# A change to a kernel

A Trainium2 kernel in Tile. Each change is traced through the code before it is run; then its result is given, and at the end why.

## The inputs

From the reference program:

~~~python
kernel_name = 'mk_decoder_postln_d1_seqx_r4_ea8e71'
~~~

The reference program's inputs, by name, type and shape:

~~~text
x: float32 [32, 256, 256]
ctx_1024: float32 [32, 256, 256]
mask_Bx1x1xS2_ik0: int32 [32, 1, 1, 256]
L0_attn_wq: float32 [256, 256]
L0_attn_wk: float32 [256, 256]
L0_attn_wv: float32 [256, 256]
L0_xattn_Wq: float32 [256, 256]
L0_xattn_bq: float32 [256]
L0_xattn_Wk: float32 [256, 256]
L0_xattn_bk: float32 [256]
L0_xattn_Wv: float32 [256, 256]
L0_xattn_bv: float32 [256]
L0_xattn_Wo: float32 [256, 256]
L0_xattn_bo: float32 [256]
L0_ffn_router_w: float32 [256, 8]
L0_ffn_router_b: float32 [8]
L0_ffn_w1: float32 [8, 256, 1024]
L0_ffn_b1: float32 [8, 1024]
L0_ffn_w2: float32 [8, 1024, 256]
L0_ffn_b2: float32 [8, 256]
~~~

## The kernel

This version passes the check below.

~~~python
from contextlib import ExitStack
import heapq
import numpy as np
import concourse.bass as bass
import concourse.tile as tile
from concourse import mybir
from concourse.masks import make_identity
F32 = mybir.dt.float32
F16 = mybir.dt.float16
I32 = mybir.dt.int32
U32 = mybir.dt.uint32
AF = mybir.ActivationFunctionType
ALU = mybir.AluOpType
AX = mybir.AxisListType
PSUM = bass.MemoryType.PSUM
DRAM = bass.MemoryType.DRAM
MANUAL = {mybir.EngineType.PE}
WS = 64.0
MS = 256.0
MSC = 64.0
EPS = 1e-5
MASKC = (61024.0, 61024.0, 22.3125)
QC = 32768.0
E = 8
D = 256
HID = 1024
NH = 16
ROW = 272
BIGID = 1 << 20
class Timeline:
    def __init__(self):
        self.heap, self.n = [], 0
    def add(self, time, gen):
        heapq.heappush(self.heap, (time, self.n, gen))
        self.n += 1
    def run(self):
        while self.heap:
            time, _, gen = heapq.heappop(self.heap)
            try:
                self.add(time + next(gen), gen)
            except StopIteration:
                pass
def decoder(tc, t, NB, CAP):
    nc = tc.nc
    ctx = ExitStack()
    NTOK = NB * 256
    ST = CAP // 128
    dram = ctx.enter_context(tc.tile_pool(name="dram", bufs=1, space=DRAM))
    const = ctx.enter_context(tc.tile_pool(name="const", bufs=1))
    buf = dram.tile([E * CAP, ROW], F32, name="buf")
    yb = dram.tile([NTOK, D], F32, name="yb")
    ident = const.tile([128, 128], F32, name="ident")
    make_identity(nc, ident)
    cst = const.tile([128, 128], F16, name="utri")
    nc.sync.dma_start(out=cst, in_=t["utri"])
    ones16 = const.tile([128, 128], F16, name="ones16")
    nc.vector.memset(ones16, 1.0)
    ropeC = const.tile([128, 2, 16], F32, name="ropeC")
    nc.sync.dma_start(out=ropeC, in_=t["ropec"])
    ropeS = const.tile([128, 2, 16], F32, name="ropeS")
    nc.sync.dma_start(out=ropeS, in_=t["ropes"])
    iota8 = const.tile([128, 8], F32, name="iota8")
    nc.sync.dma_start(out=iota8, in_=t["iota8"].partition_broadcast(128))
    ioslot = const.tile([128, 8], F32, name="ioslot")
    nc.vector.tensor_scalar(ioslot, iota8, float(CAP), None, ALU.mult)
    iotok = const.tile([128, 2], F32, name="iotok")
    nc.sync.dma_start(out=iotok, in_=t["iotok"])
    mhalf = const.tile([128, 2], F32, name="mhalf")
    nc.gpsimd.memset(mhalf, -0.5)
    cmask = const.tile([128, NH, 3], F32, name="cmask")
    for i, v in enumerate(MASKC):
        nc.gpsimd.memset(cmask[:, :, i], v)
    zrow = const.tile([128, ROW], F32, name="zrow")
    nc.gpsimd.memset(zrow, 0.0)
    nc.gpsimd.memset(zrow[:, 264:265].bitcast(I32), BIGID)
    for e in range(E):
        nc.scalar.dma_start(
            out=buf[e * CAP:(e + 1) * CAP, :].rearrange("(a p) c -> p a c", p=128),
            in_=zrow.unsqueeze(1).to_broadcast([128, ST, ROW]),
        )
    att = ExitStack()
    selfp = att.enter_context(tc.tile_pool(name="selfp", bufs=1))
    inp = att.enter_context(tc.tile_pool(name="inp", bufs=2))
    wp = att.enter_context(tc.tile_pool(name="attw", bufs=1))
    whi = wp.tile([128, 2, 1792], F16, name="whi")
    wlo = wp.tile([128, 2, 1792], F16, name="wlo")
    with tc.tile_pool(name="wst", bufs=1) as wst:
        for a, b in ((0, 512), (512, 768), (768, 1280), (1280, 1792)):
            wf = wst.tile([128, 2, b - a], F32, name=f"wf{a}")
            nc.sync.dma_start(out=wf, in_=t["wall"][:, :, a:b])
            nc.scalar.activation(whi[:, :, a:b], wf, AF.Copy, scale=WS)
            nc.vector.scalar_tensor_tensor(
                wlo[:, :, a:b], wf, WS, whi[:, :, a:b], ALU.mult, ALU.subtract)
    WQK, WV, WCQ, WCKV, WCO = (0, 512), (512, 768), (768, 1024), (1024, 1536), (1536, 1792)
    rw_hi = wp.tile([128, 2, 8], F16, name="rw_hi")
    rw_lo = wp.tile([128, 2, 8], F16, name="rw_lo")
    rwf = wp.tile([128, 2, 8], F32, name="rwf")
    nc.sync.dma_start(out=rwf, in_=t["rw"])
    nc.scalar.activation(rw_hi, rwf, AF.Copy, scale=MS)
    nc.vector.scalar_tensor_tensor(rw_lo, rwf, MS, rw_hi, ALU.mult, ALU.subtract)
    biases = wp.tile([128, 1024], F32, name="biases")
    nc.scalar.dma_start(out=biases, in_=t["bias"].partition_broadcast(128))
    bq, bk, bv, bo = (biases[:, i * 256:(i + 1) * 256] for i in range(4))
    rb = wp.tile([128, 8], F32, name="rb")
    nc.scalar.dma_start(out=rb, in_=t["rb"].partition_broadcast(128))
    mki = wp.tile([128, 2, NB], I32, name="mki")
    nc.sync.dma_start(out=mki, in_=t["mask"])
    mkf = wp.tile([128, 2, NB], F32, name="mkf")
    nc.vector.tensor_scalar(mkf, mki, 0, None, ALU.not_equal)
    mk16 = wp.tile([128, 2, NB], F16, name="mk16")
    nc.vector.tensor_copy(mk16, mkf)
    anyv = wp.tile([128, NB], F32, name="anyv")
    anys = wp.tile([128, NB], F32, name="anys")
    mka = wp.tile([128, 2, NB], F32, name="mka")
    with tc.tile_pool(name="pmask", bufs=1, space=PSUM) as pmk:
        cnt = pmk.tile([128, NB], F32, name="cnt")
        for j in range(2):
            nc.tensor.matmul(cnt, ones16, mk16[:, j, :], start=j == 0, stop=j == 1)
        nc.vector.tensor_scalar(anyv, cnt, 1.0, None, ALU.min)
    nc.vector.tensor_scalar(anys, anyv, 1.0 / WS, None, ALU.mult)
    nc.vector.tensor_tensor(mka, mkf, anyv.unsqueeze(1).to_broadcast([128, 2, NB]), ALU.subtract)
    qn, kn, vag = {}, {}, {}
    for kind, pool in (("s", selfp), ("c", wp)):
        for s in range(2):
            q = pool.tile([128, 2, 2, 8, 64], F16, name=f"qn_{kind}{s}")
            qf = q.rearrange("p a t h d -> p (a t h) d")
            nc.vector.memset(qf[:, :, 48:64], 0.0)
            nc.vector.memset(qf[:, :, 48:51], QC)
            qn[kind, s] = q
            v = pool.tile([128, 2, NH, 32], F32, name=f"vag_{kind}{s}")
            nc.gpsimd.memset(v[:, :, :, 16:32], 1.0)
            vag[kind, s] = v
        k = pool.tile([128, 2, NH, 64], F16, name=f"kn_{kind}")
        nc.vector.memset(k[:, :, :, 48:64], 0.0)
        nc.vector.memset(k[:, :, :, 51:53], MSC)
        kn[kind] = k
    NRACC = 3
    racc = [wp.tile([128, 8], F16, name=f"racc{i}") for i in range(NRACC)]
    nc.vector.memset(racc[0], 0.0)
    stk = att.enter_context(tc.tile_pool(name="stk", bufs=2))
    one = att.enter_context(tc.tile_pool(name="one", bufs=1))
    ptp = att.enter_context(tc.tile_pool(name="ptp", bufs=8))
    wrk = att.enter_context(tc.tile_pool(name="wrk", bufs=2))
    sml = att.enter_context(tc.tile_pool(name="sml", bufs=4))
    pS = att.enter_context(tc.tile_pool(name="pS", bufs=2, space=PSUM))
    pT = att.enter_context(tc.tile_pool(name="pT", bufs=2, space=PSUM))
    pA = att.enter_context(tc.tile_pool(name="pA", bufs=1, space=PSUM))
    pM = att.enter_context(tc.tile_pool(name="pM", bufs=1, space=PSUM))
    state = {}
    flat = lambda a: a.rearrange("p h d -> p (h d)")
    tok = lambda tt: slice(tt * 128, tt * 128 + 128)
    def dep(a, b):
        tc.add_manual_dep(
            a.ins, b.ins.name, mybir.DependencyInfo(
                mybir.DependencyClass.NoSync, mybir.DependencyReason.DATA), reason="order")
    def proj(ps, hi, lo, cols):
        a, b = cols
        k = 0
        for c in range(2):
            for st, w in ((hi(c), whi), (hi(c), wlo), (lo(c), whi)):
                nc.tensor.matmul(ps, st, w[:, c, a:b], start=k == 0, stop=k == 5)
                k += 1
    def load_split(src, tag):
        f = inp.tile([128, 2, 256], F32, name=f"{tag}f")
        nc.sync.dma_start(out=f, in_=src)
        h = inp.tile([128, 2, 256], F16, name=f"{tag}h")
        nc.scalar.copy(h, f)
        l = inp.tile([128, 2, 256], F16, name=f"{tag}l")
        nc.gpsimd.tensor_tensor(l, f, h, ALU.subtract)
        return h, l
    def put(dst, slots, r):
        v = dst[:, :, :, 0:48].rearrange("p a h (s d) -> p a h s d", d=16)
        his, lo = slots
        nc.scalar.copy(
            v[:, :, :, his, :],
            r.rearrange("p (a h o d) -> p a h o d", a=2, o=1, d=16).to_broadcast([128, 2, 8, 2, 16]))
        nc.gpsimd.tensor_tensor(
            v[:, :, :, lo, :], r.rearrange("p (a h d) -> p a h d", a=2, d=16), v[:, :, :, 0, :],
            ALU.subtract)
    def put_q(q, tt, r):
        put(q[:, :, tt], (slice(0, 2), 2), r)
    def put_k(k, tt, r):
        put(k[:, tt].rearrange("p (a h) d -> p a h d", a=2), (slice(0, 3, 2), 1), r)
    def tr_q(dst, q):
        nc.sync.dma_start_transpose(
            out=dst.rearrange("p a t j k -> p (a t j) k"), in_=q.rearrange("p a t h d -> p (a t h d)"))
    def tr_k(dst, k):
        nc.sync.dma_start_transpose(
            out=dst.rearrange("p t j k -> p (t j) k"), in_=k.rearrange("p t h d -> p (t h d)"))
    def stacks(kind, b):
        state["st", kind, b] = (
            stk.tile([128, 2, 8, 128], F16, name=f"k_{kind}"),
            stk.tile([128, 2, 2, 4, 128], F16, name=f"q_{kind}"),
            one.tile([128, 2, 2, 4, 128], F16, name=f"qm_{kind}"))
        return state["st", kind, b]
    def self_prep(b):
        h, l = load_split(t["xT"][:, b], "xs")
        xn = wrk.tile([128, 2, 256], F32, name="xn")
        nc.sync.dma_start(out=xn, in_=t["xn"][b])
        state["x", b] = xn
        ks, qs, _ = stacks("s", b)
        v, q, k = vag["s", b % 2], qn["s", b % 2], kn["s"]
        yield PREP[0]
        for tt in range(2):
            ts = tok(tt)
            ps = pM.tile([128, 512], F32, name="pm")
            proj(ps, lambda c: h[:, c, ts], lambda c: l[:, c, ts], WQK)
            p3 = ps.rearrange("p (h d) -> p h d", d=16)
            cb = ropeC[:, tt, :].unsqueeze(1).to_broadcast([128, 32, 16])
            sb = ropeS[:, tt, :].unsqueeze(1).to_broadcast([128, 32, 16])
            t1 = wrk.tile([128, 512], F32, name="t1")
            t2 = wrk.tile([128, 512], F32, name="t2")
            nc.vector.tensor_tensor(t1.rearrange("p (h d) -> p h d", d=16), p3, cb, ALU.mult)
            nc.vector.tensor_tensor(t2.rearrange("p (h d) -> p h d", d=16), p3, sb, ALU.mult)
            r = wrk.tile([128, 512], F32, name="r")
            two = lambda a: a.rearrange("p (a w) -> p a w", w=2)
            nc.gpsimd.tensor_tensor(two(r), two(t1), two(t2)[:, :, ::-1], ALU.add)
            put_q(q, tt, r[:, 0:256])
            put_k(k, tt, r[:, 256:512])
            if tt == 1:
                tr_q(qs, q)
                tr_k(ks, k)
            yield PREP[1 + tt]
        for tt in range(2):
            ts = tok(tt)
            pv = pM.tile([128, 512], F32, name="pm")
            proj(pv[:, 0:256], lambda c: h[:, c, ts], lambda c: l[:, c, ts], WV)
            nc.scalar.activation(
                v[:, tt, :, 0:16], pv[:, 0:256].rearrange("p (h d) -> p h d", d=16),
                AF.Copy, scale=1.0 / WS)
            yield PREP[3 + tt]
    def cross_kv(b):
        h, l = load_split(t["cT"][:, b], "xc")
        ks, _, _ = stacks("c", b)
        v, k = vag["c", b % 2], kn["c"]
        yield KV[0]
        for tt in range(2):
            ts = tok(tt)
            ps = pM.tile([128, 512], F32, name="pm")
            proj(ps, lambda c: h[:, c, ts], lambda c: l[:, c, ts], WCKV)
            r = wrk.tile([128, 256], F32, name="rk")
            nc.vector.scalar_tensor_tensor(r, ps[:, 0:256], 1.0 / WS, bk, ALU.mult, ALU.add)
            nc.vector.scalar_tensor_tensor(
                v[:, tt, :, 0:16], ps[:, 256:512].rearrange("p (h d) -> p h d", d=16), 1.0 / WS,
                bv.rearrange("p (h d) -> p h d", d=16), ALU.mult, ALU.add)
            nc.gpsimd.tensor_scalar(k[:, tt, :, 48:51], cmask, mka[:, tt, b:b + 1], None, ALU.mult)
            put_k(k, tt, r)
            if tt == 1:
                tr_k(ks, k)
            yield KV[1]
    def smax(kind, b):
        ks, qs, qm = state["st", kind, b]
        q = qn[kind, b % 2]
        mx = sml.tile([128, 2, NH], F32, name="mx")
        for J in range(4):
            for tt in range(2):
                ts = tok(tt)
                ps = pS.tile([128, 2, 2, 256], F32, name="ps")
                for j in range(2):
                    for p in range(2):
                        rows = slice(64 * p, 64 * p + 51)
                        nc.tensor.matmul(
                            ps[:, p, j, :], qs[rows, J // 2, tt, 2 * (J % 2) + j, :],
                            ks[rows, :, 2 * J + j, :],
                            start=True, stop=True)
                nc.vector.tensor_reduce(
                    mx[:, tt, 4 * J:4 * J + 4].rearrange("p (j w) -> p w j", w=2), ps, AX.X, ALU.max)
                yield SSTEP
            if J % 2 == 1:
                a = J // 2
                mh = mx[:, :, 8 * a:8 * a + 8]
                hi = q[:, a, :, :, 51]
                nc.vector.tensor_scalar(hi, mh, -1.0 / MSC, None, ALU.mult)
                nc.vector.scalar_tensor_tensor(
                    q[:, a, :, :, 52], mh, -1.0 / MSC, hi, ALU.mult, ALU.subtract)
                nc.sync.dma_start_transpose(
                    out=qm[:, a].rearrange("p t j k -> p (t j) k"),
                    in_=q[:, a].rearrange("p t h d -> p (t h d)"))
    def expav(kind, b):
        ks, _, qm = state["st", kind, b]
        v = vag[kind, b % 2]
        oT = one.tile([128, 4, 256], F32, name=f"oT_{kind}")
        state["oT", kind, b] = oT
        pts = {}
        pav = None
        def av(g, kk):
            nonlocal pav
            if g % 2 == 0 and kk == 0:
                pav = pA.tile([128, 2, 256], F32, name="pav")
            for i in range(4):
                hd = 4 * g + i
                nc.tensor.matmul(
                    pav[32 * i:32 * i + 32, g % 2, :], v[:, kk, hd, :], pts[hd][:, kk, :],
                    start=kk == 0, stop=kk == 1, tile_position=(0, 32 * i))
            if g % 2 == 1 and kk == 1:
                nc.scalar.copy(oT[:, g - 1:g + 1, :], pav)
        for j in range(8):
            ps = [pT.tile([128, 2, 256], F32, name="pt") for _ in range(2)]
            for half in range(2):
                for p in range(2):
                    rows = slice(64 * p, 64 * p + 53)
                    nc.tensor.matmul(
                        ps[p][:, half, :], ks[rows, half, j, :], qm[rows, j // 4, :, j % 4, :],
                        start=True, stop=True)
            for p in range(2):
                pt = ptp.tile([128, 2, 256], F32, name="ptsb")
                nc.scalar.activation(pt, ps[p], AF.Exp, scale=0.25)
                pts[2 * j + p] = pt
            yield 1.0
            if j >= 2:
                av(j // 2 - 1, j % 2)
            yield 1.0
        yield 1.0
        av(3, 0)
        yield 0.5
        av(3, 1)
    def out_natural(kind, b, tt):
        oT = state["oT", kind, b]
        ps = pM.tile([128, 512], F32, name="pm")
        for g in range(4):
            nc.tensor.transpose(ps[:, g * 128:(g + 1) * 128], oT[:, g, tok(tt)], ident)
        p3 = ps.rearrange("p (h d) -> p h d", d=32)
        rc = sml.tile([128, NH], F32, name="rc")
        nc.vector.reciprocal(rc, p3[:, :, 16])
        o = wrk.tile([128, 256], F32, name=f"on_{kind}")
        nc.vector.tensor_tensor(
            o.rearrange("p (h d) -> p h d", d=16), p3[:, :, 0:16],
            rc.unsqueeze(2).to_broadcast([128, NH, 16]), ALU.mult)
        return o
    def norm(y, x):
        s6 = sml.tile([128, 6], F32, name="s6")
        nc.vector.bn_stats(s6, y)
        mv = sml.tile([128, 2], F32, name="mv")
        nc.vector.bn_aggr(mv, s6)
        rs = sml.tile([128, 2], F32, name="rs")
        nc.gpsimd.tensor_scalar(rs[:, 0:1], mv[:, 1:2], EPS, None, ALU.add)
        nc.gpsimd.tensor_tensor(rs[:, 0:1], rs[:, 0:1], mhalf[:, 0:1], ALU.pow)
        nc.vector.scalar_tensor_tensor(rs[:, 1:2], mv[:, 0:1], -1.0, rs[:, 0:1], ALU.mult, ALU.mult)
        nc.scalar.activation(x, y, AF.Identity, bias=rs[:, 1:2], scale=rs[:, 0:1])
    def split(x, hl):
        nc.vector.tensor_copy(hl[:, 0:256], x)
        nc.gpsimd.tensor_tensor(hl[:, 256:512], x, hl[:, 0:256], ALU.subtract)
    def tr_x(hl, name):
        w = one.tile([128, 2, 4, 128], F16, name=name)
        nc.sync.dma_start_transpose(
            out=w.rearrange("p t c k -> p (t c) k"), in_=hl.rearrange("p t c -> p (t c)"))
        return w
    def self_fin(b):
        xn = state.pop(("x", b))
        x1b = wrk.tile([128, 2, 256], F32, name="x1b")
        state["x1b", b] = x1b
        bqa = wrk.tile([128, 256], F32, name="bqa")
        nc.vector.tensor_scalar(bqa, bq, anyv[:, b:b + 1], None, ALU.mult)
        hl = one.tile([128, 2, 512], F16, name="x1hl")
        for tt in range(2):
            o = out_natural("s", b, tt)
            y = wrk.tile([128, 256], F32, name="y1")
            nc.gpsimd.tensor_tensor(y, o, xn[:, tt, :], ALU.add)
            x1 = wrk.tile([128, 256], F32, name="x1")
            norm(y, x1)
            split(x1, hl[:, tt])
            nc.gpsimd.tensor_tensor(x1b[:, tt, :], x1, bo, ALU.add)
            if tt == 1:
                xT = tr_x(hl, "x1T")
            yield FIN[tt]
        _, qs, _ = state["st", "c", b]
        q = qn["c", b % 2]
        for tt in range(2):
            ps = pM.tile([128, 512], F32, name="pm")
            proj(ps[:, 0:256], lambda c: xT[:, tt, c, :], lambda c: xT[:, tt, 2 + c, :], WCQ)
            r = wrk.tile([128, 256], F32, name="rq")
            nc.vector.scalar_tensor_tensor(
                r, ps[:, 0:256], anys[:, b:b + 1], bqa, ALU.mult, ALU.add)
            put_q(q, tt, r)
            if tt == 1:
                tr_q(qs, q)
            yield FIN[2 + tt]
    def cross_fin(b):
        x1b = state.pop(("x1b", b))
        hl = one.tile([128, 2, 512], F16, name="ohl")
        for tt in range(2):
            o = out_natural("c", b, tt)
            split(o, hl[:, tt])
            if tt == 1:
                oTr = tr_x(hl, "oTr")
            yield FINC[tt]
        row = wrk.tile([128, 2, ROW], F32, name="row")
        x2 = wrk.tile([128, 2, 256], F32, name="x2")
        hl = row[:, :, 0:256].bitcast(F16)
        for tt in range(2):
            ps = pM.tile([128, 512], F32, name="pm")
            proj(ps[:, 0:256], lambda c: oTr[:, tt, c, :], lambda c: oTr[:, tt, 2 + c, :], WCO)
            y = wrk.tile([128, 256], F32, name="y2")
            nc.vector.scalar_tensor_tensor(
                y, ps[:, 0:256], 1.0 / WS, x1b[:, tt, :], ALU.mult, ALU.add)
            norm(y, x2[:, tt, :])
            split(x2[:, tt, :], hl[:, tt])
            if tt == 1:
                xT = one.tile([128, 2, 4, 128], F16, name="x2T")
                for u in range(2):
                    nc.sync.dma_start_transpose(out=xT[:, u], in_=hl[:, u])
            yield FINC[2 + tt]
        nc.sync.dma_start(
            out=yb[b * 256:(b + 1) * 256, :].rearrange("(a p) c -> p a c", p=128), in_=x2)
        pr = pM.tile([128, 512], F32, name="pm")
        lg = pr[:, 0:16].rearrange("p (t e) -> p t e", e=8)
        for tt in range(2):
            k = 0
            for c in range(2):
                for st, w in ((c, rw_hi), (c, rw_lo), (2 + c, rw_hi)):
                    nc.tensor.matmul(
                        lg[:, tt, :], xT[:, tt, st, :], w[:, c, :], start=k == 0, stop=k == 5)
                    k += 1
        l = sml.tile([128, 2, 8], F32, name="l")
        nc.vector.scalar_tensor_tensor(
            l, lg, 1.0 / MS, rb.unsqueeze(1).to_broadcast([128, 2, 8]), ALU.mult, ALU.add)
        m = sml.tile([128, 2], F32, name="m")
        nc.vector.tensor_reduce(m, l, AX.X, ALU.max)
        nc.vector.tensor_tensor(l, l, m.unsqueeze(2).to_broadcast([128, 2, 8]), ALU.subtract)
        ex = sml.tile([128, 2, 8], F32, name="ex")
        nc.scalar.activation(ex, l, AF.Exp)
        s = sml.tile([128, 2], F32, name="s")
        nc.vector.tensor_reduce(s, ex, AX.X, ALU.add)
        rc = sml.tile([128, 2], F32, name="rcs")
        nc.vector.reciprocal(rc, s)
        gates = row[:, :, 256:264]
        nc.vector.tensor_tensor(gates, ex, rc.unsqueeze(2).to_broadcast([128, 2, 8]), ALU.mult)
        nc.gpsimd.tensor_scalar(
            row[:, :, 264].bitcast(I32), iotok, float(b * 256), None, ALU.add)
        nc.gpsimd.memset(row[:, :, 265:ROW], 0.0)
        m8 = sml.tile([128, 2, 8], F32, name="m8")
        i8 = sml.tile([128, 2, 8], U32, name="i8")
        for tt in range(2):
            nc.vector.max(m8[:, tt, :], gates[:, tt, :])
            nc.vector.max_index(i8[:, tt, :], m8[:, tt, :], gates[:, tt, :])
        ix = sml.tile([128, 2, 2], F32, name="ix")
        nc.vector.tensor_copy(ix, i8[:, :, 0:2])
        oh = sml.tile([128, 4, 8], F32, name="oh")
        nc.vector.tensor_tensor(
            oh, iota8.unsqueeze(1).to_broadcast([128, 4, 8]),
            ix.rearrange("p t c -> p (t c)").unsqueeze(2).to_broadcast([128, 4, 8]), ALU.is_equal)
        oh4 = oh.rearrange("p (t c) e -> p t c e", c=2)
        mk = sml.tile([128, 2, 8], F16, name="mk")
        nc.vector.tensor_tensor(mk, oh4[:, :, 0, :], oh4[:, :, 1, :], ALU.add)
        yield FINC[4]
        r0, r1 = racc[b % NRACC], racc[(b + 1) % NRACC]
        pp = pM.tile([128, 512], F32, name="pm")
        pos = pp[:, 0:16].rearrange("p (t e) -> p t e", e=8)
        nc.tensor.matmul(pos[:, 0, :], cst, mk[:, 0, :], start=True, stop=False)
        nc.tensor.matmul(pos[:, 0, :], ones16, r0, start=False, stop=True)
        nc.tensor.matmul(pos[:, 1, :], cst, mk[:, 1, :], start=True, stop=False)
        nc.tensor.matmul(pos[:, 1, :], ones16, mk[:, 0, :], start=False, stop=False)
        nc.tensor.matmul(pos[:, 1, :], ones16, r0, start=False, stop=True)
        rt = sml.tile([128, 8], F16, name="rt")
        nc.vector.tensor_tensor(rt, mk[:, 0, :], mk[:, 1, :], ALU.add)
        nc.vector.tensor_tensor(r1, r0, rt, ALU.add)
        ov = sml.tile([128, 2, 8], F32, name="ov")
        nc.vector.tensor_scalar(ov, pos, float(CAP), float(BIGID), ALU.is_ge, ALU.mult)
        sl = sml.tile([128, 2, 8], F32, name="sl")
        nc.vector.tensor_tensor(sl, pos, ioslot.unsqueeze(1).to_broadcast([128, 2, 8]), ALU.add)
        nc.vector.tensor_tensor(sl, sl, ov, ALU.add)
        sel = sml.tile([128, 2, 2, 8], F32, name="sel")
        nc.vector.tensor_tensor(
            sel, oh4, sl.unsqueeze(2).to_broadcast([128, 2, 2, 8]), ALU.mult)
        six = sml.tile([128, 2, 2], F32, name="six")
        nc.vector.tensor_reduce(six, sel, AX.X, ALU.add)
        sxi = sml.tile([128, 4], I32, name="sxi")
        nc.vector.tensor_copy(sxi, six.rearrange("p t c -> p (t c)"))
        for tt in range(2):
            for c in range(2):
                nc.gpsimd.indirect_dma_start(
                    buf[:], bass.IndirectOffsetOnAxis(ap=sxi[:, 2 * tt + c:2 * tt + c + 1], axis=0),
                    row[:, tt, :], None, bounds_check=E * CAP - 1, oob_is_err=False)
    SSTEP = 1.85
    PREP = (7.0, 2.5, 6.0, 5.0, 0.0)
    KV = (7.0, 2.0)
    FIN = (1.5, 8.5, 1.7, 0.0)
    FINC = (1.5, 7.0, 1.5, 9.0, 5.0)
    PER = 32.0
    tl = Timeline()
    for b in range(NB):
        z = PER * b
        tl.add(z - 30.0, self_prep(b))
        tl.add(z + 0.0, smax("s", b))
        tl.add(z + 13.5, expav("s", b))
        tl.add(z + 27.0, cross_kv(b))
        tl.add(z + 32.5, self_fin(b))
        tl.add(z + 50.0, smax("c", b))
        tl.add(z + 63.5, expav("c", b))
        tl.add(z + 82.5, cross_fin(b))
    with tc.manual_schedule(engines=MANUAL):
        tl.run()
    att.close()
    with tc.tile_pool(name="ew", bufs=2) as ew, tc.tile_pool(name="est", bufs=2) as est, \
            tc.tile_pool(name="ex", bufs=2) as exq, tc.tile_pool(name="eh", bufs=2) as eh, \
            tc.tile_pool(name="ec", bufs=1) as ec, tc.tile_pool(name="eo", bufs=4) as eo, \
            tc.tile_pool(name="p1", bufs=4, space=PSUM) as p1, \
            tc.tile_pool(name="p2", bufs=4, space=PSUM) as p2:
        b1t = ec.tile([128, E, 8], F32, name="b1t")
        nc.scalar.dma_start(out=b1t, in_=t["b1"])
        for e in range(E):
            w1h = ew.tile([128, 2, HID], F16, name="w1h")
            w1l = ew.tile([128, 2, HID], F16, name="w1l")
            w2h = ew.tile([128, 8, D], F16, name="w2h")
            w2l = ew.tile([128, 8, D], F16, name="w2l")
            for src, hh, ll, n in ((t["w1"][e], w1h, w1l, 2), (t["w2"][e], w2h, w2l, 8)):
                wf = est.tile([128, n, 2048 // n], F32, name="wf")
                nc.sync.dma_start(out=wf, in_=src.rearrange("(c p) n -> p c n", p=128))
                nc.scalar.activation(hh, wf, AF.Copy, scale=MS)
                nc.vector.scalar_tensor_tensor(ll, wf, MS, hh, ALU.mult, ALU.subtract)
            b2t = ew.tile([128, D], F32, name="b2t")
            nc.sync.dma_start(out=b2t, in_=t["b2"][e:e + 1, :].partition_broadcast(128))
            meta = ew.tile([128, ST, 9], F32, name="meta")
            nc.sync.dma_start(
                out=meta, in_=buf[e * CAP:(e + 1) * CAP, 256:265].rearrange("(a p) c -> p a c", p=128))
            c0 = 0
            while c0 < CAP:
                n = min(512, CAP - c0)
                xe = exq.tile([128, 4, 512], F16, name="xe")
                nc.sync.dma_start_transpose(
                    out=xe[:, :, 0:n],
                    in_=buf[e * CAP + c0:e * CAP + c0 + n, 0:256].bitcast(F16))
                hh = eh.tile([128, 8, 512], F16, name="hh")
                hl = eh.tile([128, 8, 512], F16, name="hl")
                for hc in range(8):
                    ps = p1.tile([128, 512], F32, name="ph")
                    k = 0
                    hs = slice(hc * 128, hc * 128 + 128)
                    for c in range(2):
                        for w, xi in ((w1h, c), (w1l, c), (w1h, 2 + c)):
                            nc.tensor.matmul(
                                ps[:, 0:n], w[:, c, hs], xe[:, xi, 0:n], start=k == 0, stop=k == 5)
                            k += 1
                    hf = eo.tile([128, 512], F32, name="hf")
                    nc.scalar.activation(
                        hf[:, 0:n], ps[:, 0:n], AF.Gelu, bias=b1t[:, e, hc:hc + 1], scale=1.0 / MS)
                    nc.vector.tensor_copy(hh[:, hc, 0:n], hf[:, 0:n])
                    nc.gpsimd.tensor_tensor(hl[:, hc, 0:n], hf[:, 0:n], hh[:, hc, 0:n], ALU.subtract)
                for s in range(n // 128):
                    ss = slice(s * 128, s * 128 + 128)
                    po = p2.tile([128, 512], F32, name="po")
                    k = 0
                    for hc in range(8):
                        for st, w in ((hh, w2h), (hh, w2l), (hl, w2h)):
                            nc.tensor.matmul(
                                po[:, 0:256], st[:, hc, ss], w[:, hc, :], start=k == 0, stop=k == 23)
                            k += 1
                    a = c0 // 128 + s
                    o = eo.tile([128, D], F32, name="o")
                    nc.vector.scalar_tensor_tensor(o, po[:, 0:256], 1.0 / MS, b2t, ALU.mult, ALU.add)
                    og = eo.tile([128, D], F32, name="og")
                    nc.vector.tensor_scalar(og, o, meta[:, a, e:e + 1], None, ALU.mult)
                    nc.gpsimd.indirect_dma_start(
                        yb[:], bass.IndirectOffsetOnAxis(ap=meta[:, a, 8:9].bitcast(I32), axis=0),
                        og, None, bounds_check=NTOK - 1, oob_is_err=False, compute_op=ALU.add)
                c0 += n
    with tc.tile_pool(name="fy", bufs=4) as fy, tc.tile_pool(name="fs", bufs=6) as fs:
        for b in range(NB):
            y = fy.tile([128, 2, D], F32, name="y")
            nc.sync.dma_start(
                out=y, in_=yb[b * 256:(b + 1) * 256, :].rearrange("(a p) c -> p a c", p=128))
            o = fy.tile([128, 2, D], F32, name="o")
            mv = fs.tile([128, 2, 2], F32, name="mv")
            for tt in range(2):
                s6 = fs.tile([128, 6], F32, name="s6")
                nc.vector.bn_stats(s6, y[:, tt, :])
                nc.vector.bn_aggr(mv[:, tt, :], s6)
            rs = fs.tile([128, 2, 2], F32, name="rs")
            nc.gpsimd.tensor_scalar(rs[:, :, 0], mv[:, :, 1], EPS, None, ALU.add)
            nc.gpsimd.tensor_tensor(rs[:, :, 0], rs[:, :, 0], mhalf, ALU.pow)
            nc.vector.scalar_tensor_tensor(
                rs[:, :, 1], mv[:, :, 0], -1.0, rs[:, :, 0], ALU.mult, ALU.mult)
            nc.scalar.activation(
                o[:, 0, :], y[:, 0, :], AF.Identity, bias=rs[:, 0, 1:2], scale=rs[:, 0, 0:1])
            nc.gpsimd.tensor_scalar(
                o[:, 1, :], y[:, 1, :], mv[:, 1, 0:1], rs[:, 1, 0:1], ALU.subtract, ALU.mult)
            nc.scalar.dma_start(
                out=t["out"][b * 256:(b + 1) * 256, :].rearrange("(a p) c -> p a c", p=128), in_=o)
    ctx.close()
def tables():
    pos = np.arange(256, dtype=np.float32)
    inv = (np.float32(1.0) / np.float32(10000.0) ** (np.arange(0, 16, 2, dtype=np.float32) / np.float32(16)))
    ang = np.outer(pos, inv.astype(np.float32)).astype(np.float32)
    c = np.cos(ang).astype(np.float32) / np.float32(WS)
    s = np.sin(ang).astype(np.float32) / np.float32(WS)
    C = np.repeat(c, 2, axis=1)
    S = np.stack([s, -s], axis=2).reshape(256, 16)
    lay = lambda a: np.ascontiguousarray(a.reshape(2, 128, 16).transpose(1, 0, 2))
    p = np.arange(128)
    return {
        "ropec": lay(C), "ropes": lay(S),
        "utri": (p[:, None] < p[None, :]).astype(np.float16),
        "iota8": np.arange(8, dtype=np.float32)[None, :],
        "iotok": (p[:, None] + 128 * np.arange(2)[None, :]).astype(np.float32),
    }
def layout(i):
    A = lambda n: np.asarray(i[n])
    x = A("x")
    ctx = A("ctx_1024")
    NB = x.shape[0]
    chunk = lambda w: np.ascontiguousarray(w.reshape(2, 128, -1).transpose(1, 0, 2))
    tr = lambda a: np.ascontiguousarray(a.reshape(NB, 256, 2, 128).transpose(3, 0, 2, 1))
    wall = np.concatenate([A("L0_attn_wq").T, A("L0_attn_wk").T, A("L0_attn_wv").T,
                           A("L0_xattn_Wq").T, A("L0_xattn_Wk").T, A("L0_xattn_Wv").T,
                           A("L0_xattn_Wo").T], axis=1)
    d = {
        "xT": tr(x), "cT": tr(ctx),
        "xn": np.ascontiguousarray(x.reshape(NB, 2, 128, 256).transpose(0, 2, 1, 3)),
        "mask": np.ascontiguousarray(A("mask_Bx1x1xS2_ik0").reshape(NB, 2, 128).transpose(2, 1, 0)),
        "wall": chunk(wall),
        "rw": chunk(A("L0_ffn_router_w")),
        "bias": np.concatenate([A("L0_xattn_b" + c) for c in "qkvo"])[None, :],
        "rb": A("L0_ffn_router_b")[None, :],
        "w1": A("L0_ffn_w1"), "w2": A("L0_ffn_w2"), "b2": A("L0_ffn_b2"),
        "b1": np.ascontiguousarray(A("L0_ffn_b1").reshape(8, 8, 128).transpose(2, 0, 1)),
    }
    d.update(tables())
    return d
def build(arrays, NB, CAP):
    import concourse.bacc as bacc
    nc = bacc.Bacc("TRN2", target_bir_lowering=False, num_devices=1)
    t = {}
    for k, a in arrays.items():
        t[k] = nc.dram_tensor(f"in_{k}", a.shape, mybir.dt.from_np(a.dtype), kind="ExternalInput").ap()
    t["out"] = nc.dram_tensor("out_0", (NB * 256, 256), F32, kind="ExternalOutput").ap()
    with tile.TileContext(nc) as tc:
        decoder(tc, t, NB, CAP)
    return nc
def kernel(**inputs):
    from concourse.bass_utils import run_bass_kernel_spmd
    arrays = layout(inputs)
    NB = arrays["xT"].shape[1]
    CAP = max(1, -(-NB * 256 * 5 // (E * 4)))
    nc = build(arrays, NB, CAP)
    r = run_bass_kernel_spmd(nc, [{f"in_{k}": a for k, a in arrays.items()}], core_ids=[0])
    return r.results[0]["out_0"].reshape(NB, 256, 256)
~~~

## The check

Each version is built for the chip and then run in the instruction-level simulator with its race detector on. The run must end, and the outputs must be finite and agree with the reference within bounds. A version can fail by a data race, a semaphore race, a deadlock, NaN or inf, wrong values, a read of memory that it has not written, or a refusal by the build. The simulator fills memory that was never written with NaN and refuses most reads of bytes that still belong to an earlier tile. Tile gives a tile its slot at its first write; tiles of one tag take their slots in the order in which the code first writes them, while other ready work may be reordered; a deadlock over slots is found when the kernel is built.

## Change 1, to the kernel above

~~~diff
--- before.py
+++ after.py
@@ -119,7 +119,7 @@
         nc.vector.tensor_scalar(anyv, cnt, 1.0, None, ALU.min)
     nc.vector.tensor_scalar(anys, anyv, 1.0 / WS, None, ALU.mult)
     nc.vector.tensor_tensor(mka, mkf, anyv.unsqueeze(1).to_broadcast([128, 2, NB]), ALU.subtract)
-    qn, kn, vag = {}, {}, {}
+    qn, kn, knf, vag = {}, {}, {}, {}
     for kind, pool in (("s", selfp), ("c", wp)):
         for s in range(2):
             q = pool.tile([128, 2, 2, 8, 64], F16, name=f"qn_{kind}{s}")
@@ -130,16 +130,19 @@
             v = pool.tile([128, 2, NH, 32], F32, name=f"vag_{kind}{s}")
             nc.gpsimd.memset(v[:, :, :, 16:32], 1.0)
             vag[kind, s] = v
-        k = pool.tile([128, 2, NH, 64], F16, name=f"kn_{kind}")
-        nc.vector.memset(k[:, :, :, 48:64], 0.0)
-        nc.vector.memset(k[:, :, :, 51:53], MSC)
-        kn[kind] = k
+        k = pool.tile([128, 2, 8, 256], F16, name=f"kn_{kind}")
+        nc.gpsimd.memset(k, 0.0)
+        kd = k[:, :, :, 64:192].rearrange("p t j (w d) -> p t j w d", w=2)
+        for tt in range(2):
+            nc.vector.memset(kd[:, tt, :, :, 51:53], MSC)
+        kn[kind] = kd
+        knf[kind] = k
     NRACC = 3
     racc = [wp.tile([128, 8], F16, name=f"racc{i}") for i in range(NRACC)]
     nc.vector.memset(racc[0], 0.0)
     stk = att.enter_context(tc.tile_pool(name="stk", bufs=2))
     one = att.enter_context(tc.tile_pool(name="one", bufs=1))
-    ptp = att.enter_context(tc.tile_pool(name="ptp", bufs=8))
+    ptp = att.enter_context(tc.tile_pool(name="ptp", bufs=7))
     wrk = att.enter_context(tc.tile_pool(name="wrk", bufs=2))
     sml = att.enter_context(tc.tile_pool(name="sml", bufs=4))
     pS = att.enter_context(tc.tile_pool(name="pS", bufs=2, space=PSUM))
@@ -161,7 +164,7 @@
                 nc.tensor.matmul(ps, st, w[:, c, a:b], start=k == 0, stop=k == 5)
                 k += 1
     def load_split(src, tag):
-        f = inp.tile([128, 2, 256], F32, name=f"{tag}f")
+        f = one.tile([128, 2, 256], F32, name=f"{tag}f")
         nc.sync.dma_start(out=f, in_=src)
         h = inp.tile([128, 2, 256], F16, name=f"{tag}h")
         nc.scalar.copy(h, f)
@@ -171,26 +174,26 @@
     def put(dst, slots, r):
         v = dst[:, :, :, 0:48].rearrange("p a h (s d) -> p a h s d", d=16)
         his, lo = slots
-        nc.scalar.copy(
-            v[:, :, :, his, :],
-            r.rearrange("p (a h o d) -> p a h o d", a=2, o=1, d=16).to_broadcast([128, 2, 8, 2, 16]))
-        nc.gpsimd.tensor_tensor(
-            v[:, :, :, lo, :], r.rearrange("p (a h d) -> p a h d", a=2, d=16), v[:, :, :, 0, :],
-            ALU.subtract)
+        _, a, h, d = r.shape
+        nc.scalar.copy(v[:, :, :, his, :], r.unsqueeze(3).to_broadcast([128, a, h, 2, d]))
+        nc.gpsimd.tensor_tensor(v[:, :, :, lo, :], r, v[:, :, :, 0, :], ALU.subtract)
     def put_q(q, tt, r):
-        put(q[:, :, tt], (slice(0, 2), 2), r)
+        if tt == 0:
+            nc.gpsimd.memset(q.rearrange("p a t h d -> p (a t h) d")[:, :, 51:53], 0.0)
+        put(q[:, :, tt], (slice(0, 2), 2), r.rearrange("p (a h d) -> p a h d", a=2, d=16))
     def put_k(k, tt, r):
-        put(k[:, tt].rearrange("p (a h) d -> p a h d", a=2), (slice(0, 3, 2), 1), r)
+        put(k[:, tt], (slice(0, 3, 2), 1),
+            r.rearrange("p (j w d) -> p j w d", w=2, d=16)[:, :, ::-1, :])
     def tr_q(dst, q):
         nc.sync.dma_start_transpose(
             out=dst.rearrange("p a t j k -> p (a t j) k"), in_=q.rearrange("p a t h d -> p (a t h d)"))
-    def tr_k(dst, k):
+    def tr_k(dst, kind, tt):
         nc.sync.dma_start_transpose(
-            out=dst.rearrange("p t j k -> p (t j) k"), in_=k.rearrange("p t h d -> p (t h d)"))
+            out=dst[:, tt], in_=knf[kind][:, tt].rearrange("p j d -> p (j d)"))
     def stacks(kind, b):
         state["st", kind, b] = (
-            stk.tile([128, 2, 8, 128], F16, name=f"k_{kind}"),
-            stk.tile([128, 2, 2, 4, 128], F16, name=f"q_{kind}"),
+            stk.tile([128, 2, NH, 128], F16, name=f"k_{kind}"),
+            one.tile([128, 2, 2, 4, 128], F16, name=f"q_{kind}"),
             one.tile([128, 2, 2, 4, 128], F16, name=f"qm_{kind}"))
         return state["st", kind, b]
     def self_prep(b):
@@ -212,14 +215,13 @@
             t2 = wrk.tile([128, 512], F32, name="t2")
             nc.vector.tensor_tensor(t1.rearrange("p (h d) -> p h d", d=16), p3, cb, ALU.mult)
             nc.vector.tensor_tensor(t2.rearrange("p (h d) -> p h d", d=16), p3, sb, ALU.mult)
-            r = wrk.tile([128, 512], F32, name="r")
             two = lambda a: a.rearrange("p (a w) -> p a w", w=2)
-            nc.gpsimd.tensor_tensor(two(r), two(t1), two(t2)[:, :, ::-1], ALU.add)
-            put_q(q, tt, r[:, 0:256])
-            put_k(k, tt, r[:, 256:512])
+            nc.gpsimd.tensor_tensor(two(t1), two(t1), two(t2)[:, :, ::-1], ALU.add)
+            put_q(q, tt, t1[:, 0:256])
+            put_k(k, tt, t1[:, 256:512])
+            tr_k(ks, "s", tt)
             if tt == 1:
                 tr_q(qs, q)
-                tr_k(ks, k)
             yield PREP[1 + tt]
         for tt in range(2):
             ts = tok(tt)
@@ -243,10 +245,11 @@
             nc.vector.scalar_tensor_tensor(
                 v[:, tt, :, 0:16], ps[:, 256:512].rearrange("p (h d) -> p h d", d=16), 1.0 / WS,
                 bv.rearrange("p (h d) -> p h d", d=16), ALU.mult, ALU.add)
-            nc.gpsimd.tensor_scalar(k[:, tt, :, 48:51], cmask, mka[:, tt, b:b + 1], None, ALU.mult)
+            nc.gpsimd.tensor_scalar(
+                k[:, tt, :, :, 48:51], cmask.rearrange("p (j w) c -> p j w c", w=2),
+                mka[:, tt, b:b + 1], None, ALU.mult)
             put_k(k, tt, r)
-            if tt == 1:
-                tr_k(ks, k)
+            tr_k(ks, "c", tt)
             yield KV[1]
     def smax(kind, b):
         ks, qs, qm = state["st", kind, b]
@@ -255,16 +258,13 @@
         for J in range(4):
             for tt in range(2):
                 ts = tok(tt)
-                ps = pS.tile([128, 2, 2, 256], F32, name="ps")
-                for j in range(2):
-                    for p in range(2):
-                        rows = slice(64 * p, 64 * p + 51)
-                        nc.tensor.matmul(
-                            ps[:, p, j, :], qs[rows, J // 2, tt, 2 * (J % 2) + j, :],
-                            ks[rows, :, 2 * J + j, :],
-                            start=True, stop=True)
-                nc.vector.tensor_reduce(
-                    mx[:, tt, 4 * J:4 * J + 4].rearrange("p (j w) -> p w j", w=2), ps, AX.X, ALU.max)
+                ps = pS.tile([128, 4, 256], F32, name="ps")
+                for i in range(4):
+                    h = 4 * J + i
+                    nc.tensor.matmul(
+                        ps[:, i, :], qs[:, h // 8, tt, (h // 2) % 4, :], ks[:, :, h ^ 1, :],
+                        start=True, stop=True)
+                nc.vector.tensor_reduce(mx[:, tt, 4 * J:4 * J + 4], ps, AX.X, ALU.max)
                 yield SSTEP
             if J % 2 == 1:
                 a = J // 2
@@ -296,11 +296,10 @@
                 nc.scalar.copy(oT[:, g - 1:g + 1, :], pav)
         for j in range(8):
             ps = [pT.tile([128, 2, 256], F32, name="pt") for _ in range(2)]
-            for half in range(2):
-                for p in range(2):
-                    rows = slice(64 * p, 64 * p + 53)
+            for p in range(2):
+                for half in range(2):
                     nc.tensor.matmul(
-                        ps[p][:, half, :], ks[rows, half, j, :], qm[rows, j // 4, :, j % 4, :],
+                        ps[p][:, half, :], ks[:, half, (2 * j + p) ^ 1, :], qm[:, j // 4, :, j % 4, :],
                         start=True, stop=True)
             for p in range(2):
                 pt = ptp.tile([128, 2, 256], F32, name="ptsb")
@@ -384,8 +383,8 @@
             if tt == 1:
                 oTr = tr_x(hl, "oTr")
             yield FINC[tt]
-        row = wrk.tile([128, 2, ROW], F32, name="row")
-        x2 = wrk.tile([128, 2, 256], F32, name="x2")
+        row = one.tile([128, 2, ROW], F32, name="row")
+        x2 = one.tile([128, 2, 256], F32, name="x2")
         hl = row[:, :, 0:256].bitcast(F16)
         for tt in range(2):
             ps = pM.tile([128, 512], F32, name="pm")
~~~

### Trace

1. The diff, hunk by hunk.
- `kn_*` grows from `[128, 2, NH, 64]` to `[128, 2, 8, 256]`. `kd` is the middle 128 columns of each pair and `knf` the whole tile.
- `ptp` goes from `bufs=8` to `bufs=7` (tag `ptsb`).
- `{tag}f` moves from `inp` (2 slots) to `one` (1 slot).
- `put`, `put_q` and `put_k` take 4-D `r`. `put_q` clears columns 51:53. `put_k` reverses the two heads of a pair.
- `tr_k` runs once per `tt`. `k_*` stacks double to `[128, 2, NH, 128]`. `q_*` moves to `one`.
- `r` of `self_prep` goes away and `t1` is added in place.
- The mask write in `cross_kv` uses the new view.
- `smax` and `expav` contract over all 128 rows, and `expav` loops `p` outside `half`.
- `row` and `x2` move to `one`.

2. Is the padded key layout right? Pair j occupies columns 256j to 256j+255: 64 zeros, slot w=0, slot w=1, 64 zeros. The `[:, :, ::-1, :]` puts head 2j+1 in slot 0 and head 2j in slot 1. Block 2j after the transpose holds zeros in rows 0-63 and head 2j+1 in rows 64-127. Block 2j+1 holds head 2j in rows 0-63 and zeros above. `ks[:, :, h ^ 1, :]` for h=0 picks block 1, for h=1 block 0, for h=15 block 14. The query block has the even head in rows 0-63, so the products match.

3. Do the extra contraction rows disturb the maximum? Rows 51 and 52 of the keys are `MSC`, and the query columns there could hold the last use's maxima. `nc.gpsimd.memset(...[:, :, 51:53], 0.0)` at `tt == 0` precedes `tr_q` at `tt == 1`, and `smax` writes column 51 only afterwards. Keys 53:64 are zero from `nc.gpsimd.memset(k, 0.0)`. All bytes read are written.

4. Are the operands legal? The `nc.gpsimd.tensor_tensor` operands in `put_k` have free dims 8, 2, 16, which is three. The source of the `nc.scalar.copy` for keys has 8, 2, 2, 16, four free dims that do not merge. The Trainium skill's SBUF page gives an operand as a 4-D tensor layout, so four step/count pairs fit; whether ACTIVATE itself has a narrower form it does not say. The GpSimd operands are all in SBUF.

5. Space in SBUF. Growth: kn +8192, k stacks +16384. Savings: ptp 2048, xsf/xcf 4096, q stacks 8192, r 4096, row 2176, x2 2048. Net +1920 bytes. The new total: const 2688, selfp 24576, inp 8192, wp 43264 + 36·NB, stk 32768, one 43136, ptp 14336, wrk 32768, sml 4736, giving 206464 + 36·NB against about 212992. For moderate NB this fits.

6. Single `q_s`: tile b is first written by `tr_q` at 32b-20.5, while `smax("s", b-1)` makes its last read at 32b-19.05. Does that lock? The transpose must wait for that matmul, but no PE instruction before it needs the new `q_s`; `smax("s", b)` starts only at 32b. It delays, nothing more. `q_c` is written at 32b+44.2, after `smax("c", b-1)` has issued its last read near 32b+31. `row`, `x2` and `{tag}f` have all their readers traced before the next writer.

7. `ptsb` with seven slots, in one `expav` starting at T. Trip j makes heads 2j and 2j+1. `av(g, 1)` is the last reader of heads 4g to 4g+3 and comes one unit after the start of trip 2g+3. At trip 3, heads 0-5 hold six slots, head 6 takes the seventh, and the exp of head 7 waits for head 0, freed by `av(0, 1)` at T+7. Does a PE instruction before `av(0, 1)` need that exp? The pending tile in `pT` is next wanted by the QK matmuls of trip 4 at T+8. Alone, one `expav` runs through.

8. Do two `expav` generators overlap? `expav("c", b)` starts at 32b+63.5, and its trip 7 is at 32b+77.5. `expav("s", b+2)` starts at 32(b+2)+13.5 = 32b+77.5. All these times are exact halves, so the trips fall at the same time. `av(2, 1)` of the cross generator is traced only at 32b+78.5. With `MANUAL = {mybir.EngineType.PE}`, PE keeps the traced order, so both sets of QK matmuls precede `av(2, 1)`.

9. Slots at that moment: heads 4-7 were freed by `av(1, 1)` in trip 5, and heads 8-13 are live, six of seven. `pT` has two slots, and each trip needs two tiles.
- If the cross trip 7 is popped first: its QK fills both `pT` slots. Exp 14 takes ptsb slot seven and frees one `pT` slot. Exp 15 needs an eighth `ptsb` slot, so it waits for heads 8-11, held until `av(2, 1)`. The self trip 0 then needs two `pT` tiles. The first gets the slot of head 14; the second needs the slot that exp 15 has still to read. Those PE matmuls stand before `av(2, 1)`.
- If the self trip 0 is first: its exp of head 0 takes the seventh slot, its exp of head 1 waits for `av(2, 1)`, and the second QK tile of cross trip 7 waits for the `pT` slot of head 1. That too stands before `av(2, 1)`.

10. Is any other release available? `av(2, 0)` has read heads 8-11, but the same tiles are read again with `kk=1`, so they stay live. The `pT` tile is freed only by its exp. The cycle is: second QK tile → waiting exp → `av(2, 1)` → second QK tile by PE order. With eight slots, six live plus two new ones fit, both first exps ran, and the second pair merely waited; this matches the passing version.

11. Does b+2 exist? `ST = CAP // 128` with `CAP = 40·NB`, and the expert region is cut into rows of 128, which asks for NB a multiple of 16. So the overlap first occurs with cross block 0 and self block 2.

12. Forecast: data layout, values and space hold. The one fault is the slot cycle between `ptsb` (7) and `pT` (2) under the fixed PE order. It is met in either tie order and therefore on every schedule, most likely as a slot deadlock during the build. The four-dim ACT copy is a lesser risk of refusal.

Verdict before the run: it deadlocks (chance of passing: 6 in 100).

### Result

The version deadlocked.

~~~text
DeadlockException: Deadlock detected!
Tile xsf_2913 (needed by I-2914, InstDMACopy from kernel.py::168) is waiting for a slot of tag 'xsf' (without tag= or offset=, a tile's tag is its name) of pool 'one' (bufs=1); all of that tag's slots are held by xsf_2249.
Tile xsh_2251 (needed by I-2252, InstTensorCopy from kernel.py::170) is waiting for a slot of tag 'xsh' (without tag= or offset=, a tile's tag is its name) of pool 'inp' (bufs=2); all of that tag's slots are held by xsh_1587, xsh_995.
Tile xn_1591 (needed by I-1592, InstDMACopy from kernel.py::202) is waiting for a slot of tag 'xn' (without tag= or offset=, a tile's tag is its name) of pool 'wrk' (bufs=2); all of that tag's slots are held by xn_573, xn_999.
Tile xch_2755 (needed by I-2756, InstTensorCopy from kernel.py::170) is waiting for a slot of tag 'xch' (without tag= or offset=, a tile's tag is its name) of pool 'inp' (bufs=2); all of that tag's slots are held by xch_1427, xch_2091.
Tile xcf_3417 (needed by I-3418, InstDMACopy from kernel.py::168) is waiting for a slot of tag 'xcf' (without tag= or offset=, a tile's tag is its name) of pool 'one' (bufs=1); all of that tag's slots are held by xcf_2753.
Tile bqa_2867 (needed by I-2868, InstTensorScalarPtr from kernel.py::352) is waiting for a slot of tag 'bqa' (without tag= or offset=, a tile's tag is its name) of pool 'wrk' (bufs=2); all of that tag's slots are held by bqa_1539, bqa_2203.
Tile ptsb_1239 (needed by I-1240, InstActivation from kernel.py::306) is waiting for a slot of tag 'ptsb' (without tag= or offset=, a tile's tag is its name) of pool 'ptp' (bufs=7); all of that tag's slots are held by ptsb_1114, ptsb_1116, ptsb_1152, ptsb_1154, ptsb_1203, ptsb_1205, ptsb_1237.
Tile pt_1242 (needed by I-1245, InstMatmult from kernel.py::301) is waiting for a slot of tag 'pt' (without tag= or offset=, a tile's tag is its name) of pool 'pT' (bufs=2); all of that tag's slots are held by pt_1232, pt_1241.
[cut]
~~~

## Trying a fix

Step 9 found this: ptsb_1239 waits on seven held `ptsb` slots, pt_1242 on pt_1232 and pt_1241. The repair tried here supplies the eighth slot; the single-slot waits follow from it. Its 2048 bytes come from dropping two 1024-byte `x1` slots.

~~~diff
--- before.py
+++ after.py
@@ -143,5 +143,5 @@
     stk = att.enter_context(tc.tile_pool(name="stk", bufs=2))
     one = att.enter_context(tc.tile_pool(name="one", bufs=1))
-    ptp = att.enter_context(tc.tile_pool(name="ptp", bufs=7))
+    ptp = att.enter_context(tc.tile_pool(name="ptp", bufs=8))
     wrk = att.enter_context(tc.tile_pool(name="wrk", bufs=2))
     sml = att.enter_context(tc.tile_pool(name="sml", bufs=4))
@@ -356,5 +356,5 @@
             y = wrk.tile([128, 256], F32, name="y1")
             nc.gpsimd.tensor_tensor(y, o, xn[:, tt, :], ALU.add)
-            x1 = wrk.tile([128, 256], F32, name="x1")
+            x1 = y
             norm(y, x1)
             split(x1, hl[:, tt])
~~~

Six live heads and two new ones fit in eight slots, so the first trip's exps empty both `pT` slots and PE reaches `av(2, 1)`. The normalisation now runs in place on `y1`, whose readers all precede its next use, and the SBUF total stays at 206464 + 36·NB. What remains is a fault hidden by the deadlock: the single `q_s` slot, or the key copy with four free dims. Chance of passing: 85 in 100.

The patched version passed the check.

The run confirms that eight `ptsb` slots cure the fault, with the single-slot tiles kept, so those waits did follow from it; the patched version was not run on a chip. No run tested `x1 = y` alone: with about 212,800 bytes usable, 208512 + 36·NB would fit up to about NB = 120 without it. Given up are the change's cut of `ptp` and a separate `x1`. The eighth slot was not the only possible repair: tracing `av(g, 1)` ahead of the QK matmuls of its trip was another.

## Why change 1 failed

A slot is released only after its tile's last reader. When that reader is on an engine listed in `MANUAL`, no PE instruction traced before it may depend on the release. The order of the `av` calls is the same in the kernel before the change; there `bufs=8` protected it, leaving room for both exps of the generator that starts while the other still holds six tiles.

On a chip. The build stops while the instructions are being ordered, so no program exists and nothing reaches a chip.

The trace in hindsight. The forecast was right, and steps 8 to 10 decided it. Two details are false. Step 1 says that `put_q` and `put_k` take a 4-D `r`, but both still take a 2-D `r` and rearrange it for `put`. Step 7's time for `av(g, 1)` holds only for g up to 2: there is no trip 9, and `av(3, 1)` is traced after the loop, at T+17.5. No later step rests on either. Step 9 left two tie orders open; the heap's `n` favours its second, self first, because the cross generator gets a later `n` each time it is put back.

Step 4 left the four-dimensional ACT copy open, and step 12 counted it as a risk of refusal. The copy stands in the patched version, which built and ran, so that doubt is settled for the check.

To carry over. When a change lowers a pool's `bufs` and one engine keeps traced order, count the live tiles wherever two generators overlap. Then check that the instruction that frees a slot does not stand behind one that waits for it, directly or through another engine.
